# A change to a kernel

A Trainium2 kernel in raw Bass. Each change is traced through the code before it is run; then its result is given, and at the end why.

## The inputs

From the reference program:

~~~python
kernel_name = 'mk_vit_tower_d1_tok_img768_r4_e5d518'
~~~

The reference program's inputs, by name, type and shape:

~~~text
x: float32 [16, 2, 128, 128]
L0_tok_proj_w: float32 [192, 512]
L0_tok_proj_b: float32 [192]
L0_tok_pos_emb: float32 [1, 64, 192]
L0_attn_in_proj_w: float32 [768, 192]
L0_attn_conv_w: float32 [384, 1, 4]
L0_attn_conv_b: float32 [384]
L0_attn_x_proj_w: float32 [80, 384]
L0_attn_dt_proj_w: float32 [384, 48]
L0_attn_dt_proj_b: float32 [384]
L0_attn_A_log: float32 [384, 16]
L0_attn_D: float32 [384]
L0_attn_out_proj_w: float32 [192, 384]
L0_attn_alpha: float32 [384]
L0_attn_feature_gating: float32 [384]
L0_ffn_gate_w: float32 [8, 192]
L0_ffn_w1: float32 [8, 512, 192]
L0_ffn_w2: float32 [8, 192, 512]
L0_ffn_w3: float32 [8, 512, 192]
L0_ffn_ws1: float32 [512, 192]
L0_ffn_ws2: float32 [192, 512]
L0_ffn_ws3: float32 [512, 192]
~~~

## The kernel

This version passes the check below. Parts that the changes do not touch are left out, as marked.

~~~python
import numpy as np
import concourse.bass as bass
import concourse.mybir as mybir
from concourse.alu_op_type import AluOpType as ALU
from contextlib import ExitStack
F32 = mybir.dt.float32
F32R = mybir.dt.float32r
I32 = mybir.dt.int32
U32 = mybir.dt.uint32
ACT = mybir.ActivationFunctionType
AX = mybir.AxisListType
B, C_IN, IMG, PATCH = 16, 2, 128, 16
S = (IMG // PATCH) ** 2
D = 192
DA, DB = 128, D - 128
PD = C_IN * PATCH * PATCH
PK = PD // 128
T = B * S
TT = T // 128
G = 2
GT = T // G
GB = B // G
TPG = TT // G
I = 384
IC = I // 128
N = 16
R = 48
K = 4
NQ = 4
Q = N // NQ
E = 8
HID = 512
# ... lines 33 to 38 stand in the diff
def program(nc, xT_d, projT_d, projb_d, pos_d, inT_d, par_d, xpT_d, dtT_d, outT_d, gateT_d, w13T_d, w2T_d, out_d):
    ctx = ExitStack()
    with ctx:
        def sb(name, shape, dt=F32):
            return ctx.enter_context(nc.sbuf_tensor(name, shape, dt))
# ... lines 44 to 51 stand in the diff
        at = [front_at]
        def place(name, shape, dt=F32):
            size = -(-4 * int(np.prod(shape[1:])) // 32) * 32
            t = nc.alloc_sbuf_tensor_at(name, shape, dt, offset=at[0])
            at[0] += size
            return t
        projT = place("projT", [128, PK, D])
        inTa = place("inTa", [DA, 2 * I])
        inTb = place("inTb", [DB, 2 * I])
# ... lines 61 to 65 left out
        at[0] = front_at
# ... lines 67 to 70 left out
        at[0] = scan_at
# ... lines 72 to 75 left out
        states = place("states", [128, 3, NQ * GT])
        bc = place("bc", [128, 2, 2, NQ, GT])
        assert at[0] <= scan_at + 4 * (E + 1) * W13
        at[0] = scan_at
        w13 = place("w13", [128, E + 1, 3, 2 * HID], F32R)
# ... lines 81 to 84 left out
        gateTa = sb("gateTa", [DA, E])
        gateTb = sb("gateTb", [DB, E])
        w2_at = -(-nc.sbuf_base // 32) * 32
        w2 = sb("w2", [128, E + 1, HC * D])
        ident = sb("ident", [128, 128])
        ones = sb("ones", [128, 128])
        before = sb("before", [128, 128])
        iota_i = sb("iota_i", [128, SLOT_TILES], I32)
        iota = sb("iota", [128, SLOT_TILES])
# ... lines 94 to 100 stand in the diff
        rstd = sb("rstd", [128, TT])
        xnT = sb("xnT", [128, 2, T])
        ssm = sb("ssm", [R + 2 * N, G, GT])
        sg_at = -(-nc.sbuf_base // 32) * 32
        sg = sb("sg", [128, G, IC, GT])
        lg = sb("lg", [128, TT, E])
        sc = sb("sc", [128, TT, E])
        red = sb("red", [128, 4, TT])
# ... lines 109 to 115 stand in the diff
        rank = sb("rank", [128, TT, E])
        cnt = sb("cnt", [128, E])
        gt = sb("gt", [128, E * TT])
        ntile = sb("ntile", [128, E])
        tend = sb("tend", [128, E])
        base = sb("base", [128, E])
# ... lines 122 to 129 stand in the diff
        ysb = sb("ysb", [128, 2, D])
        at[0] = sg_at
        sa = place("sa", [128, 2, HID])
# ... lines 133 to 145 stand in the diff
        def state(r):
            return states[:, r, :]
        ld_x = [sem(f"ld_x{g}") for g in range(G)]
# ... lines 149 to 151 left out
        ld_w2 = sem("ld_w2")
        raw_ld = [sem(f"raw_ld{r}") for r in range(STAGE)]
        high_ok = sem("high_ok")
        low_ok = [sem(f"low_ok{half}") for half in range(2)]
# ... lines 156 to 166 left out
        xnT_ok = sem("xnT_ok")
# ... lines 168 to 184 left out
        u_ok = sem("u_ok")
        decay_free = sem("decay_free")
        state_free = sem("state_free")
        decay_ok = sem("decay_ok")
# ... lines 189 to 191 left out
        y_ok = sem("y_ok")
        op_mm = sem("op_mm")
# ... lines 194 to 199 stand in the diff
        mcum_ok = sem("mcum_ok")
        rank_mm = sem("rank_mm")
# ... lines 202 to 204 left out
        xs_ld = [sem(f"xs_ld{r}") for r in range(2)]
        xs_tr = sem("xs_tr")
# ... lines 207 to 212 left out
        hm_tr = sem("hm_tr")
        hT_ok = sem("hT_ok")
# ... lines 215 to 236 stand in the diff
            act.wait_ge(raw_ld[v % STAGE], raw_count(v))
            act.activation(w13[:, e, 2 * half, :], raw[:, v % STAGE, :], ACT.Copy).then_inc(high_ok, 1)
        def raw_count(v):
            return 16 * sum(1 + HALVES[x][1] for x in range(v % STAGE, v + 1, STAGE))
# ... lines 241 to 246 stand in the diff
        def wait(eng, signal, count):
            if not isinstance(count, int) or count > 0:
                eng.wait_ge(signal, count)
        block = ctx.enter_context(nc.Block())
        def stage_loop(eng, parts, between=None):
            def step(s, r, ends):
# ... lines 253 to 265 stand in the diff
        def _(sp):
            xT_v = xT_d.rearrange("(k p) t -> p k t", p=128)
            sp.dma_start(xT[:, :, 0:GT], xT_v[:, :, 0:GT]).then_inc(ld_x[0], 16)
            sp.dma_start(xT[:, :, GT:T], xT_v[:, :, GT:T]).then_inc(ld_x[1], 16)
            def load_half(v):
                e, half = HALVES[v]
                old = v - STAGE
                wait(sp, low_ok[old % 2], old // 2 + 1)
                if half == 0:
                    sp.dma_start(raw[:, v % STAGE, :], w13T_d[e, 0:DA, :]).then_inc(raw_ld[v % STAGE], 16)
                else:
                    for rows in (slice(0, DB), slice(DB, 128)):
                        sp.dma_start(raw[rows, v % STAGE, :], w13T_d[e, DA:D, :]).then_inc(raw_ld[v % STAGE], 16)
# ... lines 279 to 283 left out
            for g in range(G):
                sp.wait_ge(ssm_ok, g + 1)
# ... lines 286 to 288 left out
                if g == 0:
                    sp.wait_ge(patch_mm, TT)
                    sp.wait_ge(bc_st[0], 32)
                    for r in range(2):
                        load_quad(r, r)
            for e in range(E + 1):
                sp.dma_start(w2[:, e, :].rearrange("p (c d) -> p c d", c=HC),
                             w2T_d[e].rearrange("(c p) d -> p c d", p=128)).then_inc(ld_w2, 16)
            sp.wait_ge(dt_lin, IC * G)
            for v in range(STAGE):
                load_half(v)
            sp.wait_ge(bc_st[1], 32)
            with sp.Fori(0, G * Q // 2 - 1) as zz:
# ... lines 302 to 332 stand in the diff
            chain(pool.tensor_scalar(veps[:, sl], mv[:, sl, 1], EPS, 1.0, ALU.add, ALU.mult))
            pool.tensor_tensor(rstd[:, sl], veps[:, sl], neghalf[:, :], ALU.pow).then_inc(rstd_ok, 1)
        def scan_inputs(pool, g):
            with pool.Fori(0, Q // 2) as jj:
                for r in range(2):
                    pool.wait_ge(bc_ld[r], 32 * (Q // 2) * g + 32 + jj * 32)
                    for i in range(IC):
                        n = r * IC + i
                        pool.wait_ge(state_free, STEPS * g + n + 1 + jj * (2 * IC))
                        pool.tensor_tensor(
                            state(n % 3).rearrange("p (n t) -> p n t", n=NQ),
                            u[:, g, i, :].unsqueeze(1).to_broadcast([128, NQ, GT]),
                            bc[:, r, 0, :, :], ALU.mult).then_inc(dbu_ok, 1)
        @block.gpsimd
        def _(pool):
            link = [0]
            def chain(ins):
                link[0] += 1
                ins.then_inc(pool_c, 1)
                pool.wait_ge(pool_c, link[0])
            chain(pool.memset(ident[:, :], 0.0))
            pool.affine_select(out=ident[:, :], in_=ident[:, :], compare_op=ALU.not_equal, fill=1.0, base=0,
                               pattern=[[-1, 128]], channel_multiplier=1).then_inc(ident_ok, 1)
            pool.memset(neghalf[:, :], -0.5).then_inc(ident_ok, 1)
            chain(pool.memset(before[:, :], 1.0))
            pool.affine_select(out=before[:, :], in_=before[:, :], compare_op=ALU.is_gt, fill=0.0, base=0,
# ... lines 359 to 369 stand in the diff
                    pool.wait_ge(dt_ok, IC * g + i + 1)
# ... lines 371 to 381 stand in the diff
                for k in range(2):
# ... lines 383 to 403 stand in the diff
            def chain(ins):
                link[0] += 1
                ins.then_inc(act_c, 1)
                act.wait_ge(act_c, link[0])
            act.dma_start(projT[:, :, :], projT_d.rearrange("(k p) d -> p k d", p=128)).then_inc(ld_proj, 16)
            act.dma_start(projb[:, :], projb_d.partition_broadcast(128)).then_inc(ld_proj, 16)
            for half in range(2):
                act.dma_start(posb[half * S:(half + 1) * S, :], pos_d).then_inc(ld_proj, 16)
            act.dma_start(inTa[:, :], inT_d[0:DA, :]).then_inc(ld_par, 16)
            act.dma_start(inTb[:, :], inT_d[DA:D, :]).then_inc(ld_par, 16)
            act.dma_start(par[:, :, :], par_d.rearrange("(i p) n -> p i n", p=128)).then_inc(ld_par, 16)
            act.dma_start(xpT[:, :, :], xpT_d.rearrange("(i p) n -> p i n", p=128)).then_inc(ld_mid, 16)
            act.dma_start(dtT[:, :], dtT_d).then_inc(ld_mid, 16)
            act.dma_start(outT[:, :, :], outT_d.rearrange("(i p) n -> p i n", p=128)).then_inc(ld_mid, 16)
# ... lines 418 to 426 stand in the diff
            act.wait_ge(pads_ok, 1)
            for g in range(G):
                transposed_to_sbuf(act, g)
                for m in range(2 * IC):
                    n = 2 * IC * g + m
                    act.wait_ge(in_mm, n + 1)
                    if m < IC:
                        act.activation(hp[:, g, m, :, K - 1:],
                                       ps[:, 4 + n % 4, :].rearrange("p (b s) -> p b s", b=GB),
                                       ACT.Copy).then_inc(hidden_ok, 1)
                    else:
                        act.activation(sg[:, g, m - IC, :], ps[:, 4 + n % 4, :], ACT.Silu).then_inc(hidden_ok, 1)
# ... lines 439 to 456 left out
            for g in range(G):
                act.wait_ge(dt_ok, IC * (g + 1))
                with act.Fori(0, Q // 2) as jj:
                    for n in range(2 * IC):
                        r, i = n // IC, n % IC
                        act.wait_ge(decay_free, STEPS * g + n + 1 + jj * (2 * IC))
                        for q in range(NQ):
                            last = act.activation(
                                decay(n % 2)[:, q, :, 1:],
# ... lines 466 to 476 stand in the diff
                    source = xnT[:, :, 128 * s:128 * (s + 1)]
                else:
                    act.wait_ge(xs_tr, s + (1 - TT))
                    source = ps[:, 4, 0:256].rearrange("p (k n) -> p k n", k=2)
                act.activation(xs_high[:, r, :, :], source, ACT.Copy).then_inc(x_high_ok, 1)
            def silu(s, r):
                act.wait_ge(up_a, s + 1)
                wait(act, hm_ok, s - 1)
                act.activation(sa[:, r, :], ps[:, r, :], ACT.Silu).then_inc(sa_ok, 1)
            def h_copy(s, r):
                act.wait_ge(hm_tr, s + 1)
# ... lines 488 to 503 stand in the diff
            def chain(ins):
                link[0] += 1
                ins.then_inc(dve_c, 1)
                dve.wait_ge(dve_c, link[0])
            def layer_norm(n):
                tiles = range(TPG * (n % G), TPG * (n % G) + TPG)
                for t in tiles:
                    last = dve.bn_stats(stats[:, t, :], h0[:, t, :])
                chain(last)
                for t in tiles:
                    last = dve.bn_aggr(mv[:, t, :], stats[:, t, :])
                last.then_inc(aggr_ok, 1)
            def normed(n):
# ... lines 517 to 523 stand in the diff
            dve.memset(hp[:, :, :, :, 0:K - 1].rearrange("p g i b s -> p (g i b) s"), 0.0).then_inc(pads_ok, 1)
            dve.wait_ge(ld_proj, 64)
            chain(dve.tensor_tensor(posb[:, :], posb[:, :], projb[:, :], ALU.add))
            for g in range(G):
                for t in range(TPG * g, TPG * (g + 1)):
                    dve.wait_ge(patch_mm, t + 1)
                    dve.tensor_tensor(h0[:, t, :], ps[:, t % 2, 0:D], posb[:, :], ALU.add).then_inc(h0_ok, 1)
                if g:
                    normed(0)
                dve.wait_ge(h0_ok, TPG * (g + 1))
# ... lines 534 to 539 left out
            def scan_coefficients(g):
                dve.wait_ge(xp_mm, g + 1)
                dve.tensor_copy(ssm[:, g, :], ps[0:R + 2 * N, 0, :]).then_inc(ssm_ok, 1)
# ... lines 543 to 561 left out
            for i in range(IC):
                dve.tensor_scalar(diagD[:, i, :], ident[:, :], par[:, i, P_D:P_D + 1], None, ALU.mult).then_inc(diag_ok, 1)
            scan_coefficients(1)
            for g in range(G):
                for i in range(IC):
# ... lines 567 to 569 left out
                    end = dt[:, g, i, S - 1::S]
                    dve.tensor_scalar(end, end, par[:, i, P_ALPHA:P_ALPHA + 1], None, ALU.mult).then_inc(dt_ok, 1)
            dve.wait_ge(expA_ok, 1)
            dve.tensor_scalar(negA[:, :, :], negA[:, :, :], -1.0, None, ALU.mult).then_inc(negA_ok, 1)
            for g in range(G):
                with dve.Fori(0, Q // 2) as jj:
                    for n in range(2 * IC):
                        r, i = n // IC, n % IC
                        s = STEPS * g + n
                        dve.wait_ge(decay_ok, s + 1 + jj * (2 * IC))
                        dve.wait_ge(dbu_ok, s + 1 + jj * (2 * IC))
                        dve.tensor_tensor_scan(state(n % 3), decays[:, n % 2, :], state(n % 3), 0.0,
                                               ALU.mult, ALU.add).then_inc(decay_free, 1)
                        dve.wait_ge(decay_free, s + 3 + jj * (2 * IC))
                        dve.tensor_tensor(state(n % 3), state(n % 3),
                                          bc[:, r, 1, :, :].rearrange("p n t -> p (n t)"),
                                          ALU.mult).then_inc(cs_ok, 1)
            dve.wait_ge(hidden_ok, 2 * IC * G)
            for g in range(G):
                dve.wait_ge(state_free, STEPS * (g + 1) + 3)
                for i in range(IC):
                    dve.tensor_tensor(sg[:, g, i, :], ps[:, YBANK[g] + i, :], sg[:, g, i, :], ALU.mult).then_inc(yevac, 1)
                dve.wait_ge(yevac, IC * (g + 1))
                for i in range(IC):
                    end = sg[:, g, i, S - 1::S]
                    dve.tensor_scalar(end, end, par[:, i, P_FG:P_FG + 1], None, ALU.mult).then_inc(y_ok, 1)
            dve.wait_ge(xn_tr, G)
            for g in range(G):
                for t in range(TPG * g, TPG * (g + 1)):
                    dve.wait_ge(op_mm, t + 1)
                    dve.tensor_tensor(h0[:, t, :], ps[:, OBANK[t % 2], 0:D], h0[:, t, :], ALU.add).then_inc(h1_ok, 1)
                if g:
# ... lines 602 to 614 stand in the diff
            def top_two():
                dve.wait_ge(lexp_ok, 1)
                chain(dve.tensor_reduce(red[:, 1, :], sc[:, :, :], AX.X, ALU.add))
                chain(dve.reciprocal(red[:, 1, :], red[:, 1, :]))
                chain(dve.tensor_tensor(sc[:, :, :], sc[:, :, :], over_e(red[:, 1, :]), ALU.mult))
                for t in range(TT):
                    last = dve.max(m8[:, t, :], sc[:, t, :])
                chain(last)
                for t in range(TT):
                    last = dve.max_index(ix[:, t, :], m8[:, t, :], sc[:, t, :])
                chain(last)
            def one_hots():
                for k in range(2):
                    last = dve.tensor_copy(ixf[:, k, :], ix[:, :, k])
                chain(last)
                for k in range(2):
                    last = dve.tensor_tensor(hot[:, k, :, :], iota[:, 0:E].unsqueeze(1).to_broadcast([128, TT, E]),
# ... lines 632 to 634 left out
                chain(dve.tensor_tensor(msum[:, :, :], hot[:, 0, :, :], hot[:, 1, :, :], ALU.add))
                for t in range(TT):
                    ins = dve.tensor_tensor(mcum[:, t + 1, :], mcum[:, t, :], msum[:, t, :], ALU.add)
# ... lines 638 to 640 left out
                        ins.then_inc(mcum_ok, 1)
            def token_weights():
# ... lines 643 to 655 stand in the diff
                chain(dve.tensor_reduce(ntile[:, :], gt_v, AX.X, ALU.add))
# ... lines 657 to 663 stand in the diff
                    last = dve.tensor_tensor(hot[:, k, :, :], hot[:, k, :, :], rank[:, :, :], ALU.mult)
                chain(last)
                chain(dve.tensor_reduce(posf[:, :, :], hot[:, :, :, :], AX.X, ALU.add))
                dve.tensor_copy(pos_i[:, :, :], posf[:, :, :]).then_inc(pos_ok, 1)
# ... lines 668 to 677 stand in the diff
                    source = xnT[:, :, 128 * s:128 * (s + 1)]
                else:
                    source = ps[:, 4, 0:256].rearrange("p (k n) -> p k n", k=2)
                dve.tensor_tensor(xs_low[:, r, :, :], source, xs_high[:, r, :, :].bitcast(F32),
                                  ALU.subtract).then_inc(x_low_ok, 1)
            def gated(s, r):
                dve.wait_ge(up_c, s + 1)
                dve.wait_ge(sa_ok, s + 1)
# ... lines 686 to 714 stand in the diff
                g = n % G
# ... lines 716 to 726 stand in the diff
                if t % TPG == 0:
                    pe.wait_ge(ld_x[t // TPG], 16)
                if t >= 2:
                    pe.wait_ge(h0_ok, t - 1)
                for k in range(PK):
                    last = pe.matmul(ps[:, t % 2, 0:D], xT[:, k, 128 * t:128 * (t + 1)], projT[:, k, :],
                                     start=(k == 0), stop=(k == PK - 1))
                last.then_inc(patch_mm, 1)
            pe.wait_ge(ident_ok, 2)
            for g in range(G):
                transposes(g)
                pe.wait_ge(xnT_ok, 2 * (g + 1))
# ... lines 739 to 750 left out
            pe.wait_ge(xnT_ok, 2 * G)
            for g in range(G):
                pe.wait_ge(h_ok, g + 1)
                for i in range(IC):
                    last = pe.matmul(ps[0:R + 2 * N, 0, :], xpT[:, i, :], h[:, g, i, :], start=(i == 0), stop=(i == IC - 1))
                last.then_inc(xp_mm, 1)
# ... lines 757 to 763 left out
            for g in range(G):
# ... lines 765 to 767 left out
                with pe.Fori(0, Q // 2) as jj:
                    for n in range(2 * IC):
                        pe.wait_ge(cs_ok, STEPS * g + n + 1 + jj * (2 * IC))
                        for q in range(NQ):
                            last = pe.matmul(ps[:, YBANK[g] + n % IC, :], ident[:, :], state(n % 3)[:, q * GT:(q + 1) * GT],
                                             start=False, stop=True, skip_group_check=True)
                        last.then_inc(state_free, 1)
            for t in range(TT):
                g, q = t // TPG, t % TPG
                if q == 0:
                    pe.wait_ge(y_ok, IC * (g + 1))
                if t >= 2:
                    pe.wait_ge(h1_ok, t - 1)
                for i in range(IC):
# ... lines 782 to 796 stand in the diff
                pe.wait_ge(xs_ld[r], s * 8 + (16 - 8 * r - 8 * TT))
# ... lines 798 to 823 stand in the diff
                for c in range(HC):
# ... lines 825 to 854 stand in the diff
           L0_attn_alpha, L0_attn_feature_gating, L0_ffn_gate_w, L0_ffn_w1, L0_ffn_w2, L0_ffn_w3,
           L0_ffn_ws1, L0_ffn_ws2, L0_ffn_ws3):
    import concourse.bacc as bacc
    from concourse.bass_utils import run_bass_kernel_spmd
# ... lines 859 to 866 stand in the diff
        "projT": a(L0_tok_proj_w).T,
        "projb": a(L0_tok_proj_b),
        "pos": a(L0_tok_pos_emb)[0],
        "inT": a(L0_attn_in_proj_w).T,
        "params": np.concatenate([a(L0_attn_conv_w)[:, 0], col(L0_attn_conv_b), col(L0_attn_dt_proj_b),
                                  a(L0_attn_A_log), col(L0_attn_D), col(L0_attn_alpha),
                                  col(L0_attn_feature_gating)], axis=1),
        "xpT": a(L0_attn_x_proj_w).T,
        "dtT": a(L0_attn_dt_proj_w).T,
# ... lines 876 to 882 stand in the diff
    args = [nc.dram_tensor("in_" + n, laid[n].shape, F32, kind="ExternalInput").ap() for n in _ARRAYS]
    out = nc.dram_tensor("out", (T, D), F32, kind="ExternalOutput").ap()
    program(nc, *args, out)
    r = run_bass_kernel_spmd(nc, [{"in_" + n: v for n, v in laid.items()}], core_ids=[0])
    return r.results[0]["out"].reshape(B, S, D)
~~~

## The check

Each version is built for the chip and then run in the instruction-level simulator with its race detector on. The run must end, and the outputs must be finite and agree with the reference within bounds. A version can fail by a data race, a semaphore race, a deadlock, NaN or inf, wrong values, a read of memory that it has not written, or a refusal by the build. The simulator fills memory that was never written with NaN and refuses most reads of bytes that still belong to an earlier tile.

## Change 1, to the kernel above

~~~diff
--- before.py
+++ after.py
@@ -33,6 +33,8 @@
 HC = HID // 128
 SLOT_TILES = 2 * T // 128 + E
 TILES = TT + SLOT_TILES
+ROW = 2 * DA + 4
+FIRST_EXPERT, WEIGHT, TOKEN = 2 * DA, 2 * DA + 1, 2 * DA + 3
 EPS = 1e-5
 PARAMS = K + 1 + 1 + N + 1 + 1 + 1
 P_CW, P_CB, P_DTB, P_A, P_D, P_ALPHA, P_FG = 0, K, K + 1, K + 2, K + 2 + N, K + 3 + N, K + 4 + N
@@ -44,8 +46,8 @@
         def sem(name):
             return ctx.enter_context(nc.semaphore(name))
         bc_d = nc.dram_tensor("bc_scratch", [2, G * N, GT], F32).ap()
-        rows_d = nc.dram_tensor("rows_scratch", [TILES * 128, 2 * DA], F32).ap()
-        y_d = nc.dram_tensor("y_scratch", [TILES * 128, D], F32).ap()
+        rows_d = nc.dram_tensor("rows_scratch", [SLOT_TILES * 128, ROW], F32).ap()
+        sum_d = nc.dram_tensor("sum_scratch", [T + 128, D], F32).ap()
         STAGE = 3
         front_at = -(-nc.sbuf_base // 32) * 32
         sb("front_memory", [128, 3584])
@@ -94,7 +96,7 @@
         steps = sb("steps", [128, TT])
         neghalf = sb("neghalf", [128, TPG])
         h0 = sb("h0", [128, TT, D])
-        xn = sb("xn", [128, TT, 2 * DA])
+        xn = sb("xn", [128, TT, ROW])
         stats = sb("stats", [128, TT, 6])
         mv = sb("mv", [128, TT, 2])
         veps = sb("veps", [128, TT])
@@ -109,7 +111,6 @@
         m8 = sb("m8", [128, TT, 8])
         ix = sb("ix", [128, TT, 8], U32)
         ixf = sb("ixf", [128, 2, TT])
-        wk = sb("wk", [128, 2, TT])
         hot = sb("hot", [128, 2, TT, E])
         msum = sb("msum", [128, TT, E])
         mcum = sb("mcum", [128, TT + 1, E])
@@ -122,8 +123,14 @@
         posf = sb("posf", [128, 2, TT])
         pos_i = sb("pos_i", [128, 2, TT], I32)
         tcmp = sb("tcmp", [128, SLOT_TILES, E])
-        tef = sb("tef", [128, TILES])
-        te = sb("te", [128, TILES], I32)
+        tef = sb("tef", [128, SLOT_TILES])
+        te = sb("te", [128, SLOT_TILES], I32)
+        token_i = sb("token_i", [128, TT + 1], I32)
+        info = sb("info", [128, SLOT_TILES, ROW - 2 * DA])
+        chosen = sb("chosen", [128, 2, SLOT_TILES])
+        weight = sb("weight", [128, SLOT_TILES])
+        token = sb("token", [128, SLOT_TILES], I32)
+        token_r = sb("token_r", [128, 2], I32)
         xs = sb("xs", [128, 2, 2 * DA])
         xs_high = sb("xs_high", [128, 2, 2, 128], F32R)
         xs_low = sb("xs_low", [128, 2, 2, 128], F32R)
@@ -133,13 +140,10 @@
         hm = place("hm", [128, 2, HID])
         hT = place("hT", [128, 2, HC, 128])
         assert at[0] <= sg_at + 4 * G * IC * GT
-        at[0] = w2_at
-        yg = [place(f"yg{k}", [128, TT, D])[:, :, :] for k in range(3)]
-        assert at[0] <= w2_at + 4 * (E + 1) * HC * D
         xT = bc[:, :, :, :, :].rearrange("p a b q t -> p (a b q t)")[:, 0:PK * T].rearrange("p (k t) -> p k t", k=PK)
         hp = decays[:, :, :].rearrange("p r n -> p (r n)")[:, 0:G * IC * GB * (S + K - 1)].rearrange(
             "p (g i b s) -> p g i b s", g=G, i=IC, b=GB)
-        zeros = states[:, 0, 0:4 * 2 * DA]
+        zeros = states[:, 0, 0:4 * ROW].rearrange("p (s d) -> p s d", s=4)
         ps = ctx.enter_context(nc.psum_tensor("ps", [128, 8, 512], F32))
         def decay(r):
             return decays[:, r, :].rearrange("p (n b s) -> p n b s", n=NQ, b=GB)
@@ -194,6 +198,7 @@
         h1_ok = sem("h1_ok")
         zero_ok = sem("zero_ok")
         zero_st = sem("zero_st")
+        ids_ok = sem("ids_ok")
         lg_mm = sem("lg_mm")
         lmax_ok = sem("lmax_ok")
         lexp_ok = sem("lexp_ok")
@@ -215,22 +220,24 @@
         down_mm = sem("down_mm")
         ysb_ok = sem("ysb_ok")
         y_st = [sem(f"y_st{r}") for r in range(2)]
-        sh_ld = sem("sh_ld")
-        gat_ld = sem("gat_ld")
-        fin_ok = sem("fin_ok")
+        info_ld = sem("info_ld")
+        slots_ok = sem("slots_ok")
+        token_ok = sem("token_ok")
+        add_start = sem("add_start")
+        spare_st = sem("spare_st")
+        sum_st = sem("sum_st")
         out_st = sem("out_st")
         STEPS = Q * IC
         YBANK = (4, 1)
         OBANK = (0, 7)
-        RANKS = 256
         rows_v = rows_d.rearrange("(s p) d -> s p d", p=128)
-        y_v = y_d.rearrange("(s p) d -> s p d", p=128)
-        out_v = out_d.rearrange("(s p) d -> s p d", p=128)
-        HALVES = [(e, half) for e in (E, *range(E)) for half in range(2)]
+        sum_v = sum_d.rearrange("(s p) d -> s p d", p=128)
+        HALVES = [(e, half) for e in range(E + 1) for half in range(2)]
         FIRST = 4
-        BEFORE_SCATTER = 10
+        FIRST_LATE = 0
+        BEFORE_SCATTER = 8
         def halves_at(s):
-            first = FIRST + 2 * (s + 1)
+            first = FIRST + 2 * (s - FIRST_LATE)
             return range(max(first, FIRST), min(first + 2, len(HALVES)))
         def high_part(act, v):
             e, half = HALVES[v]
@@ -241,6 +248,7 @@
         def low_part(eng, v):
             e, half = HALVES[v]
             eng.wait_ge(high_ok, v + 1)
+            wait(eng, low_ok[half], v // 2)
             rows = slice(DB * half, 128)
             eng.tensor_tensor(w13[rows, e, 1 + half, :], raw[rows, v % STAGE, :],
                               w13[rows, e, 2 * half, :].bitcast(F32), ALU.subtract).then_inc(low_ok[half], 1)
@@ -253,13 +261,13 @@
                 for lag, part in parts:
                     if not ends or 0 <= s + lag < TILES:
                         part(s + lag, (r + lag) % 2)
-            for s in range(-2, TT):
+            for s in range(-2, TT + 4):
                 if between:
                     between(s)
                 step(s, s % 2, True)
-            with eng.Fori(0, (TILES - TT - 2) // 2) as j:
+            with eng.Fori(0, (TILES - TT - 6) // 2) as j:
                 for r in range(2):
-                    step(j * 2 + (r + TT), r, False)
+                    step(j * 2 + (r + TT + 4), r, False)
             for s in range(TILES - 2, TILES + 1):
                 step(s, s % 2, True)
         @block.sync
@@ -302,31 +310,36 @@
                 for r in range(2):
                     sp.wait_ge(cs_ok, zz * (2 * IC) + IC * (r + 1))
                     load_quad(zz * 2 + (r + 2), r)
-            for v in range(STAGE, len(HALVES)):
+            for v in range(STAGE, halves_at(FIRST_LATE).stop):
                 load_half(v)
             def load_rows(n, r):
-                wait(sp, xs_tr, n - 1 - TT)
-                sp.dma_start(xs[:, r, :], rows_v[n]).then_inc(xs_ld[r], 16)
-            def store_result(n, r):
+                wait(sp, xs_tr, n - 1)
+                sp.dma_start(xs[:, r, :], rows_v[n][:, 0:2 * DA]).then_inc(xs_ld[r], 16)
+            def store_shared(n):
                 sp.wait_ge(ysb_ok, n + 1)
-                sp.dma_start(y_v[n], ysb[:, r, :]).then_inc(y_st[r], 16)
-            AHEAD = 4
-            for n in range(TT - AHEAD):
-                store_result(n, n % 2)
+                sp.dma_start(sum_v[n], ysb[:, n % 2, :]).then_inc(y_st[n % 2], 16)
+            EARLY = TT // 2 + 1
+            for n in range(EARLY):
+                for v in halves_at(n + FIRST_LATE + 1):
+                    load_half(v)
+                store_shared(n)
+            for v in range(halves_at(EARLY + FIRST_LATE).stop, len(HALVES)):
+                load_half(v)
             sp.wait_ge(scat_st, 16 * 2 * TT)
-            for n in range(TT, TT + 2):
+            for n in range(2):
+                load_rows(n, n)
+            sp.dma_start(info[:, :, :], rows_v[:, :, 2 * DA:].rearrange("s p d -> p s d")).then_inc(info_ld, 16)
+            for n in range(EARLY, TT - 1):
+                store_shared(n)
+            for n in range(2, 4):
                 load_rows(n, n % 2)
-                store_result(n - AHEAD, n % 2)
-            with sp.Fori(0, SLOT_TILES // 2 - 1) as j:
+            store_shared(TT - 1)
+            with sp.Fori(0, SLOT_TILES // 2 - 2) as j:
                 for r in range(2):
-                    load_rows(j * 2 + (r + TT + 2), r)
-                    store_result(j * 2 + (r + TT + 2 - AHEAD), r)
-            for n in range(TILES - AHEAD, TILES):
-                store_result(n, n % 2)
-            for r in range(2):
-                sp.wait_ge(y_st[r], 16 * TT // 2)
-            sp.dma_start(yg[2], y_v[0:TT].rearrange("s p d -> p s d")).then_inc(sh_ld, 16)
-            sp.wait_ge(sh_ld, 16)
+                    load_rows(j * 2 + (r + 4), r)
+            sp.wait_ge(sum_st, 16 * SLOT_TILES)
+            sp.dma_start(out_d, sum_d[0:T, :]).then_inc(out_st, 16)
+            sp.wait_ge(out_st, 16)
         def inverse_deviation(pool, chain, n):
             pool.wait_ge(aggr_ok, n + 1)
             sl = slice(TPG * (n % G), TPG * (n % G) + TPG)
@@ -359,11 +372,15 @@
                                pattern=[[1, 128]], channel_multiplier=-1).then_inc(consts_ok, 1)
             pool.memset(ones[:, :], 1.0).then_inc(consts_ok, 1)
             pool.iota(iota_i[:, :], pattern=[[1, SLOT_TILES]], base=0, channel_multiplier=0).then_inc(consts_ok, 1)
-            pool.memset(zeros[:, :], 0.0).then_inc(zero_ok, 1)
+            chain(pool.iota(token_i[:, :], pattern=[[128, TT + 1]], base=0, channel_multiplier=1))
+            pool.tensor_copy(xn[:, :, TOKEN], token_i[:, 0:TT]).then_inc(ids_ok, 1)
+            chain(pool.memset(zeros[:, :, :], 0.0))
+            pool.tensor_copy(zeros[:, :, TOKEN], token_i[:, TT:TT + 1].to_broadcast([128, 4])).then_inc(zero_ok, 1)
             pool.wait_ge(ident_ok, 2)
             for g in range(G):
                 inverse_deviation(pool, chain, g)
             pool.wait_ge(zero_st, 16 * (SLOT_TILES // 4))
+            pool.wait_ge(spare_st, 16)
             pool.sem_inc(state_free, 3)
             for g in range(G):
                 for i in range(IC):
@@ -371,11 +388,13 @@
                     pool.tensor_tensor(u[:, g, i, :], dt[:, g, i, :], h[:, g, i, :], ALU.mult).then_inc(u_ok, 1)
                 pool.wait_ge(u_ok, IC * (g + 1))
                 scan_inputs(pool, g)
-            pool.wait_ge(state_free, G * STEPS + 3)
-            low_part(pool, 0)
+            for v in range(FIRST):
+                wait(pool, low_ok[(v - 1) % 2], (v + 1) // 2)
+                low_part(pool, v)
+            pool.wait_ge(low_ok[1], FIRST // 2)
             for g in range(G):
                 inverse_deviation(pool, chain, G + g)
-            for v in range(2, BEFORE_SCATTER, 2):
+            for v in range(FIRST, BEFORE_SCATTER, 2):
                 low_part(pool, v)
             pool.wait_ge(pos_ok, 1)
             for t in range(TT):
@@ -383,21 +402,31 @@
                     pool.indirect_dma_start(
                         out=rows_d, out_offset=bass.IndirectOffsetOnAxis(ap=pos_i[:, k, t:t + 1], axis=0),
                         in_=xn[:, t, :], in_offset=None).then_inc(scat_st, 16)
-            for v in range(BEFORE_SCATTER, len(HALVES), 2):
-                low_part(pool, v)
+            def add_result(n, s, r):
+                pool.tensor_copy(token_r[:, r:r + 1], token[:, n]).then_inc(token_ok, 1)
+                pool.wait_ge(ysb_ok, s + 1)
+                wait(pool, sum_st, s * 16 + 16 * -TT)
+                pool.wait_ge(token_ok, s + (1 - TT))
+                pool.sem_inc(add_start, 1)
+                pool.indirect_dma_start(
+                    out=sum_d, out_offset=bass.IndirectOffsetOnAxis(ap=token_r[:, r:r + 1], axis=0),
+                    in_=ysb[:, r, :], in_offset=None, compute_op=ALU.add).then_inc(sum_st, 16)
+            pool.wait_ge(slots_ok, 1)
             for r in range(2):
-                pool.wait_ge(y_st[r], 16 * (TILES // 2))
-            for t in range(TT):
-                for k in range(2):
-                    pool.indirect_dma_start(
-                        out=yg[k][:, t, :], out_offset=None, in_=y_d,
-                        in_offset=bass.IndirectOffsetOnAxis(ap=pos_i[:, k, t:t + 1], axis=0)).then_inc(gat_ld, 16)
+                pool.wait_ge(y_st[r], 16 * TT // 2)
+            for n in range(2):
+                add_result(slice(n, n + 1), n + TT, n)
+            with pool.Fori(1, SLOT_TILES // 2) as j:
+                for r in range(2):
+                    add_result(bass.ds(j * 2 + r, 1), j * 2 + (r + TT), r)
         def transposed_to_sbuf(act, n):
             g = n % G
             act.wait_ge(xn_tr, n + 1)
-            end = DB if n < G else 128
-            act.activation(xnT[:, 0, g * GT:(g + 1) * GT], ps[:, 2, :], ACT.Copy).then_inc(xnT_ok, 1)
-            act.activation(xnT[0:end, 1, g * GT:(g + 1) * GT], ps[0:end, 3, :], ACT.Copy).then_inc(xnT_ok, 1)
+            bank, end = (2, DB) if n < G else (4, 128)
+            act.activation(xnT[:, 0, g * GT:(g + 1) * GT], ps[:, bank, :], ACT.Copy).then_inc(xnT_ok, 1)
+            act.activation(xnT[0:end, 1, g * GT:(g + 1) * GT], ps[0:end, bank + 1, :], ACT.Copy).then_inc(xnT_ok, 1)
+            if n >= G:
+                act.wait_ge(xnT_ok, 2 * (n + 1))
         @block.scalar
         def _(act):
             link = [0]
@@ -418,9 +447,9 @@
             act.dma_start(gateTa[:, :], gateT_d[0:DA, :]).then_inc(ld_mid, 16)
             act.dma_start(gateTb[:, :], gateT_d[DA:D, :]).then_inc(ld_mid, 16)
             act.wait_ge(zero_ok, 1)
-            for z in range(SLOT_TILES // 4):
-                act.dma_start(rows_v[TT + 4 * z:TT + 4 * z + 4].rearrange("s p d -> p s d"),
-                              zeros[:, :].rearrange("p (s d) -> p s d", s=4)).then_inc(zero_st, 16)
+            for z in range(0, SLOT_TILES, 4):
+                act.dma_start(rows_v[z:z + 4].rearrange("s p d -> p s d"), zeros[:, :, :]).then_inc(zero_st, 16)
+            act.dma_start(sum_v[TT], zeros[:, 0, 0:D]).then_inc(spare_st, 16)
             def conv_silu(g):
                 act.wait_ge(conv_ok, g + 1)
                 act.activation(h[:, g, :, :], u[:, g, :, :], ACT.Silu).then_inc(h_ok, 1)
@@ -466,11 +495,12 @@
                                 dt[:, g, i, :].rearrange("p (b s) -> p b s", b=GB)[:, :, 1:], ACT.Exp,
                                 scale=negA[:, i, :].rearrange("p (j r q) -> p j r q", r=2, q=NQ)[:, jj, r, q:q + 1])
                         last.then_inc(decay_ok, 1)
-            act.wait_ge(state_free, G * STEPS + 3)
+            act.wait_ge(u_ok, IC * G)
+            act.wait_ge(decay_ok, G * STEPS)
+            act.wait_ge(state_free, STEPS + 3 + 1)
             for v in range(FIRST):
                 high_part(act, v)
-            for g in range(G):
-                transposed_to_sbuf(act, G + g)
+            transposed_to_sbuf(act, G)
             def x_high(s, r):
                 wait(act, up_c, s - 1)
                 if isinstance(s, int) and s < TT:
@@ -488,16 +518,15 @@
                 act.activation(hT[:, r, :, :], ps[:, 5, :].rearrange("p (c n) -> p c n", c=HC),
                                ACT.Copy).then_inc(hT_ok, 1)
             def between(s):
-                if s == -1:
+                if s == FIRST_LATE:
+                    act.wait_ge(state_free, G * STEPS + 3)
+                if s == 0:
+                    transposed_to_sbuf(act, G + 1)
                     act.wait_ge(lmax_ok, 1)
                     act.activation(sc[:, :, :], lg[:, :, :], ACT.Exp).then_inc(lexp_ok, 1)
                 for v in halves_at(s):
                     high_part(act, v)
-            stage_loop(act, [(2, x_high), (1, silu), (0, h_copy)], between)
-            for t in range(TT):
-                act.wait_ge(fin_ok, t + 1)
-                act.dma_start(out_v[t], h0[:, t, :]).then_inc(out_st, 16)
-            act.wait_ge(out_st, 16 * TT)
+            stage_loop(act, [(1, silu), (2, x_high), (0, h_copy)], between)
         @block.vector
         def _(dve):
             link = [0]
@@ -517,7 +546,7 @@
                 dve.wait_ge(rstd_ok, n + 1)
                 for t in range(TPG * (n % G), TPG * (n % G) + TPG):
                     if n >= G:
-                        dve.tensor_scalar(xn[:, t, D:], h0[:, t, DA:], mv[:, t, 0:1], rstd[:, t:t + 1],
+                        dve.tensor_scalar(xn[:, t, D:2 * DA], h0[:, t, DA:], mv[:, t, 0:1], rstd[:, t:t + 1],
                                           ALU.subtract, ALU.mult)
                     dve.tensor_scalar(xn[:, t, 0:D], h0[:, t, :], mv[:, t, 0:1], rstd[:, t:t + 1],
                                       ALU.subtract, ALU.mult).then_inc(xn_ok, 1)
@@ -602,13 +631,12 @@
                     normed(G)
                 dve.wait_ge(h1_ok, TPG * (g + 1))
                 layer_norm(G + g)
-            normed(G + 1)
-            for v in range(1, FIRST, 2):
-                low_part(dve, v)
             def over_e(ap):
                 return ap.unsqueeze(2).to_broadcast([128, TT, E])
+            def second_rows():
+                normed(G + 1)
             def shifted_logits():
-                dve.wait_ge(lg_mm, 1)
+                dve.wait_ge(lg_mm, G)
                 chain(dve.tensor_copy(lg[:, :, :], ps[:, 7, 0:TT * E].rearrange("p (t e) -> p t e", t=TT)))
                 chain(dve.tensor_reduce(red[:, 0, :], lg[:, :, :], AX.X, ALU.max))
                 dve.tensor_tensor(lg[:, :, :], lg[:, :, :], over_e(red[:, 0, :]), ALU.subtract).then_inc(lmax_ok, 1)
@@ -643,13 +671,15 @@
                 chain(dve.tensor_tensor(red[:, 2, :], m8[:, :, 0], m8[:, :, 1], ALU.add))
                 chain(dve.tensor_scalar(red[:, 2, :], red[:, 2, :], 1e-20, None, ALU.add))
                 chain(dve.reciprocal(red[:, 2, :], red[:, 2, :]))
+                dve.wait_ge(ids_ok, 1)
+                dve.tensor_copy(xn[:, :, FIRST_EXPERT], ixf[:, 0, :])
                 for k in range(2):
-                    last = dve.tensor_tensor(wk[:, k, :], m8[:, :, k], red[:, 2, :], ALU.mult)
+                    last = dve.tensor_tensor(xn[:, :, WEIGHT + k], m8[:, :, k], red[:, 2, :], ALU.mult)
                 chain(last)
             def tile_counts():
                 dve.wait_ge(rank_mm, 1)
-                dve.tensor_copy(rank[:, :, :], ps[:, 7, RANKS:RANKS + TT * E].rearrange("p (t e) -> p t e", t=TT))
-                chain(dve.tensor_copy(cnt[:, :], ps[:, 7, RANKS + TT * E:RANKS + (TT + 1) * E]))
+                dve.tensor_copy(rank[:, :, :], ps[:, 4, 0:TT * E].rearrange("p (t e) -> p t e", t=TT))
+                chain(dve.tensor_copy(cnt[:, :], ps[:, 4, TT * E:(TT + 1) * E]))
                 gt_v = gt[:, :].rearrange("p (e k) -> p e k", k=TT)
                 chain(dve.tensor_tensor(gt_v, cnt[:, :].unsqueeze(2).to_broadcast([128, E, TT]),
                                         steps[:, :].unsqueeze(1).to_broadcast([128, E, TT]), ALU.is_gt))
@@ -657,7 +687,7 @@
                 chain(dve.tensor_tensor_scan(tend[:, :], ones[:, 0:E], ntile[:, :], 0.0, ALU.mult, ALU.add))
                 chain(dve.tensor_tensor(base[:, :], tend[:, :], ntile[:, :], ALU.subtract))
             def slots():
-                chain(dve.tensor_scalar(base[:, :], base[:, :], float(TT), 128.0, ALU.add, ALU.mult))
+                chain(dve.tensor_scalar(base[:, :], base[:, :], 128.0, None, ALU.mult))
                 chain(dve.tensor_tensor(rank[:, :, :], rank[:, :, :],
                                         base[:, :].unsqueeze(1).to_broadcast([128, TT, E]), ALU.add))
                 for k in range(2):
@@ -668,10 +698,22 @@
             def tile_experts():
                 chain(dve.tensor_tensor(tcmp[:, :, :], iota[:, :].unsqueeze(2).to_broadcast([128, SLOT_TILES, E]),
                                         tend[:, :].unsqueeze(1).to_broadcast([128, SLOT_TILES, E]), ALU.is_ge))
-                dve.memset(tef[:, 0:TT], float(E))
-                chain(dve.tensor_reduce(tef[:, TT:], tcmp[:, :, :], AX.X, ALU.add))
-                chain(dve.tensor_scalar(tef[:, TT:], tef[:, TT:], float(E - 1), None, ALU.min))
+                chain(dve.tensor_reduce(tef[:, :], tcmp[:, :, :], AX.X, ALU.add))
+                chain(dve.tensor_scalar(tef[:, :], tef[:, :], float(E - 1), None, ALU.min))
                 dve.tensor_copy(te[:, :], tef[:, :]).then_inc(te_ok, 1)
+            def slot_weights():
+                dve.wait_ge(info_ld, 16)
+                dve.tensor_copy(token[:, :], info[:, :, TOKEN - 2 * DA])
+                for k, same in enumerate((ALU.is_equal, ALU.not_equal)):
+                    last = dve.tensor_tensor(chosen[:, k, :], info[:, :, FIRST_EXPERT - 2 * DA], tef[:, :], same)
+                chain(last)
+                for k in range(2):
+                    last = dve.tensor_tensor(chosen[:, k, :], chosen[:, k, :], info[:, :, WEIGHT + k - 2 * DA], ALU.mult)
+                chain(last)
+                dve.tensor_tensor(weight[:, :], chosen[:, 0, :], chosen[:, 1, :], ALU.add).then_inc(slots_ok, 1)
+                dve.wait_ge(slots_ok, 1)
+                for r in range(2):
+                    dve.wait_ge(y_st[r], 16 * TT // 2)
             def x_low(s, r):
                 dve.wait_ge(x_high_ok, s + 1)
                 if isinstance(s, int) and s < TT:
@@ -686,29 +728,23 @@
                 dve.tensor_tensor(hm[:, r, :], ps[:, 2 + r, :], sa[:, r, :], ALU.mult).then_inc(hm_ok, 1)
             def result(s, r):
                 dve.wait_ge(down_mm, s + 1)
-                if isinstance(s, int):
+                if isinstance(s, int) and s < TT:
                     wait(dve, y_st[r], 16 * (s // 2))
-                else:
-                    dve.wait_ge(y_st[r], s * 8 - 8 * r)
-                dve.tensor_copy(ysb[:, r, :], ps[:, 6 + r, 0:D]).then_inc(ysb_ok, 1)
+                    dve.tensor_tensor(ysb[:, r, :], ps[:, 6 + r, 0:D], h0[:, s, :], ALU.add).then_inc(ysb_ok, 1)
+                    return
+                if not isinstance(s, int) or s >= TT + 2:
+                    dve.wait_ge(sum_st, s * 16 + -16 * (TT + 1))
+                n = slice(s - TT, s - TT + 1) if isinstance(s, int) else bass.ds(s + -TT, 1)
+                dve.tensor_tensor(ysb[:, r, :], ps[:, 6 + r, 0:D], weight[:, n].to_broadcast([128, D]),
+                                  ALU.mult).then_inc(ysb_ok, 1)
             def between(s):
-                for stage in {-2: (shifted_logits,), -1: (top_two,), 0: (one_hots,), 1: (token_weights, tile_counts),
-                              2: (slots,), 3: (tile_experts,)}.get(s, ()):
+                for stage in {-1: (second_rows,), 0: (shifted_logits, top_two), 1: (one_hots,), 2: (token_weights, tile_counts),
+                              3: (slots,), 4: (tile_experts,), TT + 1: (slot_weights,)}.get(s, ()):
                     stage()
                 for v in halves_at(s):
-                    if v % 2:
+                    if v % 2 or v >= BEFORE_SCATTER:
                         low_part(dve, v)
-            stage_loop(dve, [(2, x_low), (1, gated), (-1, result)], between)
-            dve.wait_ge(sh_ld, 16)
-            chain(dve.tensor_tensor(h0[:, :, :], h0[:, :, :], yg[2], ALU.add))
-            dve.wait_ge(gat_ld, 16 * 2 * TT)
-            for t in range(TT):
-                last = dve.scalar_tensor_tensor(h0[:, t, :], yg[0][:, t, :], wk[:, 0, t:t + 1], h0[:, t, :],
-                                                ALU.mult, ALU.add)
-            chain(last)
-            for t in range(TT):
-                dve.scalar_tensor_tensor(h0[:, t, :], yg[1][:, t, :], wk[:, 1, t:t + 1], h0[:, t, :],
-                                         ALU.mult, ALU.add).then_inc(fin_ok, 1)
+            stage_loop(dve, [(1, gated), (2, x_low), (-1, result)], between)
         @block.tensor
         def _(pe):
             def transposes(n):
@@ -716,11 +752,11 @@
                 pe.wait_ge(xn_ok, TPG * (n + 1))
                 if n:
                     pe.wait_ge(xnT_ok, 2 * n)
+                bank, end = (2, DB) if n < G else (4, 128)
                 for q in range(TPG):
                     t = TPG * g + q
-                    pe.transpose(ps[:, 2, 128 * q:128 * (q + 1)], xn[:, t, 0:DA], ident[:, :])
-                    end = DB if n < G else 128
-                    last = pe.transpose(ps[0:end, 3, 128 * q:128 * (q + 1)], xn[:, t, DA:DA + end], ident[:, :])
+                    pe.transpose(ps[:, bank, 128 * q:128 * (q + 1)], xn[:, t, 0:DA], ident[:, :])
+                    last = pe.transpose(ps[0:end, bank + 1, 128 * q:128 * (q + 1)], xn[:, t, DA:DA + end], ident[:, :])
                 last.then_inc(xn_tr, 1)
             pe.wait_ge(ld_proj, 64)
             for t in range(TT):
@@ -782,15 +818,15 @@
                     last = pe.matmul(ps[:, OBANK[t % 2], 0:D], sg[:, g, i, 128 * q:128 * (q + 1)], outT[:, i, :],
                                      start=(i == 0), stop=(i == IC - 1))
                 last.then_inc(op_mm, 1)
-            for g in range(G):
+            pe.wait_ge(h1_ok, TT)
+            def rows_and_logits(g):
                 transposes(G + g)
-            pe.wait_ge(h1_ok, TT)
-            pe.wait_ge(xnT_ok, 4 * G)
-            for t in range(TT):
-                o = ps[:, 7, t * E:(t + 1) * E]
-                pe.matmul(o, xnT[:, 0, 128 * t:128 * (t + 1)], gateTa[:, :], start=True, stop=False)
-                last = pe.matmul(o, xnT[0:DB, 1, 128 * t:128 * (t + 1)], gateTb[:, :], start=False, stop=True)
-            last.then_inc(lg_mm, 1)
+                pe.wait_ge(xnT_ok, 2 * (G + g + 1))
+                for t in range(TPG * g, TPG * (g + 1)):
+                    o = ps[:, 7, t * E:(t + 1) * E]
+                    pe.matmul(o, xnT[:, 0, 128 * t:128 * (t + 1)], gateTa[:, :], start=True, stop=False)
+                    last = pe.matmul(o, xnT[0:DB, 1, 128 * t:128 * (t + 1)], gateTb[:, :], start=False, stop=True)
+                last.then_inc(lg_mm, 1)
             def x_transposes(s, r):
                 if isinstance(s, int) and s < TT:
                     return
@@ -798,26 +834,25 @@
                 pe.wait_ge(x_low_ok, s)
                 pe.transpose(ps[:, 4, 0:128], xs[:, r, 0:DA], ident[:, :])
                 pe.transpose(ps[:, 4, 128:256], xs[:, r, DA:], ident[:, :]).then_inc(xs_tr, 1)
-            routed = [False]
-            def expert(s):
-                if not routed[0]:
-                    return E
-                return pe.value_load(te[0:1, s:s + 1] if isinstance(s, int) else te[0:1, bass.ds(s, 1)],
-                                     min_val=0, max_val=E)
+            def expert(weights, s):
+                if isinstance(s, int) and s < TT:
+                    return weights[:, 0]
+                n = slice(s - TT, s - TT + 1) if isinstance(s, int) else bass.ds(s + -TT, 1)
+                return weights[:, 1:E + 1][:, pe.value_load(te[0:1, n], min_val=0, max_val=E - 1)]
             def up(s, r):
-                e = expert(s)
+                we = expert(w13, s)
                 pe.wait_ge(x_low_ok, s + 1)
                 wait(pe, hm_ok, s - 1)
                 high, low = xs_high[:, r, :, :], xs_low[:, r, :, :]
                 for c, done in ((0, up_a), (1, up_c)):
                     o = ps[:, 2 * c + r, :]
-                    wh, wl, we = (w13[:, e, k, c * HID:(c + 1) * HID] for k in range(3))
+                    wh, wl, ends = (we[:, k, c * HID:(c + 1) * HID] for k in range(3))
                     pe.matmul(o, high[:, 0, :], wh, start=True, stop=False)
                     pe.matmul(o, high[:, 0, :], wl, start=False, stop=False)
                     pe.matmul(o, low[:, 0, :], wh, start=False, stop=False)
                     pe.matmul(o, low[:, 0, :], wl, start=False, stop=False)
-                    pe.matmul(o, high[:, 1, :], we, start=False, stop=False)
-                    pe.matmul(o, low[:, 1, :], we, start=False, stop=True).then_inc(done, 1)
+                    pe.matmul(o, high[:, 1, :], ends, start=False, stop=False)
+                    pe.matmul(o, low[:, 1, :], ends, start=False, stop=True).then_inc(done, 1)
             def h_transposes(s, r):
                 pe.wait_ge(hm_ok, s + 1)
                 wait(pe, hT_ok, s)
@@ -825,30 +860,33 @@
                     last = pe.transpose(ps[:, 5, 128 * c:128 * (c + 1)], hm[:, r, 128 * c:128 * (c + 1)], ident[:, :])
                 last.then_inc(hm_tr, 1)
             def down(s, r):
-                e = expert(s)
+                we = expert(w2, s)
                 pe.wait_ge(hT_ok, s + 1)
                 wait(pe, ysb_ok, s - 1)
                 for c in range(HC):
-                    last = pe.matmul(ps[:, 6 + r, 0:D], hT[:, r, c, :], w2[:, e, c * D:(c + 1) * D],
+                    last = pe.matmul(ps[:, 6 + r, 0:D], hT[:, r, c, :], we[:, c * D:(c + 1) * D],
                                      start=(c == 0), stop=(c == HC - 1))
                 last.then_inc(down_mm, 1)
             def between(s):
-                if s == 1:
+                if s == -2:
+                    rows_and_logits(0)
+                    pe.wait_ge(ld_w2, 16 * (E + 1))
+                    for half in range(2):
+                        pe.wait_ge(low_ok[half], 1)
+                if s == 0:
+                    rows_and_logits(1)
+                if s == 2:
                     pe.wait_ge(mcum_ok, 1)
                     pe.wait_ge(consts_ok, 3)
-                    o = ps[:, 7, RANKS:RANKS + (TT + 1) * E]
+                    o = ps[:, 4, 0:(TT + 1) * E]
                     pe.matmul(o, ones[:, :], mcum[:, :, :].rearrange("p t e -> p (t e)"), start=True, stop=True)
                     pe.matmul(o[:, 0:TT * E], before[:, :], msum[:, :, :].rearrange("p t e -> p (t e)"),
                               start=False, stop=True, skip_group_check=True).then_inc(rank_mm, 1)
-                if s == TT - 2:
+                if s == TT - 1:
                     pe.wait_ge(te_ok, 1)
                     for half in range(2):
                         pe.wait_ge(low_ok[half], E + 1)
-                    routed[0] = True
-            pe.wait_ge(ld_w2, 16 * (E + 1))
-            for half in range(2):
-                pe.wait_ge(low_ok[half], 1)
-            stage_loop(pe, [(2, x_transposes), (1, up), (0, h_transposes), (-1, down)], between)
+            stage_loop(pe, [(1, up), (2, x_transposes), (0, h_transposes), (-1, down)], between)
 _ARRAYS = ("xT", "projT", "projb", "pos", "inT", "params", "xpT", "dtT", "outT", "gateT", "w13T", "w2T")
 def kernel(x, L0_tok_proj_w, L0_tok_proj_b, L0_tok_pos_emb, L0_attn_in_proj_w, L0_attn_conv_w, L0_attn_conv_b,
            L0_attn_x_proj_w, L0_attn_dt_proj_w, L0_attn_dt_proj_b, L0_attn_A_log, L0_attn_D, L0_attn_out_proj_w,
@@ -859,8 +897,8 @@
     a = np.asarray
     col = lambda v: a(v).reshape(I, 1)
     side = IMG // PATCH
-    w1 = np.concatenate([a(L0_ffn_w1), a(L0_ffn_ws1)[None]]).transpose(0, 2, 1)
-    w3 = np.concatenate([a(L0_ffn_w3), a(L0_ffn_ws3)[None]]).transpose(0, 2, 1)
+    w1 = np.concatenate([a(L0_ffn_ws1)[None], a(L0_ffn_w1)]).transpose(0, 2, 1)
+    w3 = np.concatenate([a(L0_ffn_ws3)[None], a(L0_ffn_w3)]).transpose(0, 2, 1)
     laid = {
         "xT": (a(x).reshape(B, C_IN, side, PATCH, side, PATCH).transpose(0, 1, 2, 4, 3, 5)
                .reshape(T, PD).T),
@@ -876,7 +914,7 @@
         "outT": a(L0_attn_out_proj_w).T,
         "gateT": a(L0_ffn_gate_w).T,
         "w13T": np.concatenate([w1, w3], axis=2),
-        "w2T": np.concatenate([a(L0_ffn_w2), a(L0_ffn_ws2)[None]]).transpose(0, 2, 1),
+        "w2T": np.concatenate([a(L0_ffn_ws2)[None], a(L0_ffn_w2)]).transpose(0, 2, 1),
     }
     laid = {n: np.ascontiguousarray(v) for n, v in laid.items()}
     nc = bacc.Bacc("TRN2", target_bir_lowering=False, num_devices=1)
~~~

### Trace

1. Diff, hunk by hunk.
 - `ROW`=260, columns 256..259; `rows_d` is [3072, 260] without the shared tiles; `sum_d` is [1152, 192].
 - `xn` widens; `wk`, `yg` go; `token_i`, `info`, `chosen`, `weight`, `token`, `token_r` come; `zeros` becomes 4×260.
 - New semaphores; `HALVES` runs in e order, shared weights at e=0; `halves_at` is shifted; `low_part` gets a wait.
 - Stage loop: 12 unrolled trips, then `Fori` of 9.
 - SP: interleaved loads and stores, `info`, one final copy.
 - Pool: ids, `spare_st`, early low parts, `add_result` accumulating DMAs.
 - ACT: earlier high parts, transposes read banks 4/5.
 - DVE: stages moved, `slot_weights`, weighted `result`.
 - PE: logits split, ranks in bank 4, `expert` takes views.
 - Host: w1, w3, w2 put shared first.

2. Constants: TT=8, G=2, TPG=4, IC=3, STEPS=12, SLOT_TILES=24, TILES=32. Python trips are s=-2..11, `Fori` covers 12..29, the tail 30..32. Lag 2 reaches 31 at s=29 and lag -1 reaches 31 at s=32. TT+4 is even, so parity holds. Every tile is visited once.

3. `halves_at(0)` is 4,5; s=6 gives 16,17; s=7 is empty. SP loads through 5, then 6..15 in the five EARLY trips, then 16,17. Pool takes low parts 0..3, 4 and 6; DVE takes 5, 7 and 8..17. Can two engines increment `low_ok[half]` unordered? `wait(eng, low_ok[half], v // 2)` serialises them: v=8 waits for four even ones, pool's 6 included. No semaphore race there.

4. Do loads and stores deadlock? `load_half(8)` needs low part 5 (DVE, s=0); `load_half(9)` needs pool's 6. These follow `store_shared(0)`, made by DVE at step 1, while DVE wants half 8 at between(2). For s=6, halves 16,17 follow `store_shared(4)`, from DVE step 5. Each wait looks backwards.

5. Early `w13` writes replace a wait for `state_free` 27 by `u_ok` 6, `decay_ok` 24 and `state_free` 16. v=0..3 covers e=0,1, the first 24576 bytes from scan_at. The buffers there are in left-out lines. `states` (24576) and `bc` (32768) are placed after them, and the printed assert bounds their end at 110592 bytes; 53248 remain before `states`, so the early writes can reach neither if those lines use the whole remainder. The waits fit dt and h: pool's reads end by `u_ok`, ACT's by `decay_ok`, and 16 = 3+13 means PE has begun g=1 beyond its opening matmuls. Which buffers lie first is not printed. The later halves come only after `act.wait_ge(state_free, G * STEPS + 3)`.

6. Transposes in banks 4/5: g=0's scan sums there were evacuated before `y_ok`, which PE waited for. Transposes(3) at between(0) wait `xnT_ok` 6; PE then waits 8, so ACT is finished before `h_transposes(0)` writes bank 5. Does ACT reach that point? Its step -1 `silu(0)` needs `up(0)`, which needs x_low(0) from DVE step -2, and `low_ok` from pool. PE's `xn_ok` 16 comes from DVE between(-1), fed by pool's inverse_deviation. No cycle.

7. Bank 7: logits for both groups come before down(1) at PE step 2. That down waits `hT_ok` 2, through `hm_ok` 2, from DVE step 0, after `shifted_logits` copied bank 7. Earlier odd out-projection tiles are closed by `pe.wait_ge(h1_ok, TT)`.

8. Bank 4 ranks at between(2): DVE reads them at its between(2). x_transposes(8) comes at PE step 6 and waits `x_low_ok` 8, from DVE step 5. Counts occupy columns 64..71, matching the reads.

9. Pipeline reorder at step s: up(s+1) needs x_low(s+1) from DVE step s-1; x_high(s+2) waits `up_c` s+1, so `xs_high[r]` is free. h_transposes(s) needs gated(s) from step s-1; down(s-1) needs result(s-3). All producers precede.

10. Row traffic. Pool waits for `zero_st` 96 before the scatters. SP waits 256 on `scat_st` before loading rows or `info`. `load_rows(2)` needs `xs_tr` 1, `load_rows(3)` needs 2; x_transposes(9) at PE step 7 needs only load 1, already issued. x_transposes(10) at step 8 needs load 2, issued after `store_shared(6)`, from step 7. `store_shared(7)` follows load 3 and needs step 8. The loop gives n=4..23. `xs_ld` values 16,16,32 match.

11. `slot_weights` at DVE between(9) waits `info_ld` and `y_st` 64 each; result(7) was made at step 8, so the eighth store can run. result(8) and (9) then find ysb free; result(10) waits `sum_st` 16, and (11) 32.

12. `add_result`: s=8 waits nothing on `sum_st`, s=9 waits 16. The copy into `token_r[r]` for s follows the wait of s-1, which proves add s-2 finished. An accumulating DMA reads then writes its destination unguarded, by the Trainium skill's DMA page, and duplicates in one DMA lose additions. Adds are serial; within a tile an expert's tokens are distinct, and padding carries 1024+p, distinct by partition. Base rows are stored (`y_st`) and the spare tile zeroed (`spare_st`) first. Fori 1..11 gives n=2..23. SP's 16·24 matches all adds.

13. Values: base now omits TT, matching `rows_d`. First choice equal to `tef` selects weight 0, otherwise weight 1; padding weights are 0. Residual enters through h0 in the shared result. `weights[:, 1:E+1]` offsets by the shared slot; `value_load` is bounded by E-1. Host concatenations agree.

14. First writes: TOKEN columns by pool, ordered by `ids_ok` into DVE and by `pos_ok` back to pool; iota and memset are chained, which the GPSIMD page's warning about cores requires. zeros is complete at `zero_ok`, and pool waits both zero DMAs before freeing states. `info` reads rows fully initialised by zero tiles.

15. Legality: pool touches only SBUF; the accumulate DMA is on GpSimd, where the DMA page puts it. DVE `result` has one PSUM operand. `add_start` has no waiter, so it cannot block. New SBUF is below 1 KiB; the full total cannot be formed from printed lines.

16. No printed line yields a fault. The riskiest access is the early high part over the scan region, closed by the `u_ok`, `decay_ok` and `state_free` 16 waits if dt and h lie first; next are the accumulating adds, closed by the `sum_st` wait. The forecast is a pass.

Verdict before the run: it passes the check (chance of passing: 79 in 100).

### Result

The version passed the check.

## Why change 1 passed

A near version deadlocked:

~~~text
DeadlockException: Deadlock detected!
simulate(): machine quiescent with 8 timeline(s) still parked — deadlock:
  Core 0: SP waits for DVE, DVE waits for ACT, ACT waits for PE, PE waits for SP.
  The program has branches, so an instruction said to be still to come may never run.
  Core 0: SP is stuck at I-197 (DMACopy, kernel.py:319): ysb_ok (Sem176) is 7 and must be >= 8. DVE I-1666 (TensorTensor, kernel.py:727) would add 1, but comes 2 instructions after I-1663, where DVE is stuck; 6 more instructions would add to it.
[cut]
~~~

From that version to this one (the hunks that bear on the fault; 7 others are left out):

~~~diff
--- before.py
+++ after.py
@@ -329,10 +330,13 @@
                 load_rows(n, n)
             sp.dma_start(info[:, :, :], rows_v[:, :, 2 * DA:].rearrange("s p d -> p s d")).then_inc(info_ld, 16)
-            for n in range(EARLY, TT):
+            for n in range(EARLY, TT - 1):
                 store_shared(n)
-            with sp.Fori(0, SLOT_TILES // 2 - 1) as j:
+            for n in range(2, 4):
+                load_rows(n, n % 2)
+            store_shared(TT - 1)
+            with sp.Fori(0, SLOT_TILES // 2 - 2) as j:
                 for r in range(2):
-                    load_rows(j * 2 + (r + 2), r)
-            sp.wait_ge(sum_st, 16 * (1 + SLOT_TILES))
+                    load_rows(j * 2 + (r + 4), r)
+            sp.wait_ge(sum_st, 16 * SLOT_TILES)
             sp.dma_start(out_d, sum_d[0:T, :]).then_inc(out_st, 16)
             sp.wait_ge(out_st, 16)
~~~

The riskiest place is SP's one in-order stream of waits, which mixes shared stores with row loads. In each stage-loop trip PE runs `x_transposes(s + 2)` before `down(s - 1)`. At s=8 it needs the load of slot 2 (tile 10) before it can run `down(7)`, and `result(7)` needs `down(7)`.

The near version put every remaining store before that load: `for n in range(EARLY, TT): store_shared(n)`. So `store_shared(7)` waited for `ysb_ok` 8, and the load that PE needed stood behind it. The message fits: SP is held with `ysb_ok` at 7 of 8. DVE waits for ACT, likely in `x_low(10)`; ACT waits for PE, likely in `x_high(10)` on `xs_tr`; PE waits for SP, likely on `xs_ld`.

This version stops the stores at `range(EARLY, TT - 1)`, issues `load_rows(n, n % 2)` for n=2 and 3, and only then calls `store_shared(TT - 1)`. Those loads wait for `xs_tr` 1 and 2, which `x_transposes(8)` and `x_transposes(9)` give at PE trips 6 and 7. `store_shared(6)` needs `result(6)` of trip 7. Every wait points back to an earlier trip.

The deciding rule comes from the code: a wait on SP holds everything after it. The message confirms the cycle.

On a chip. No chip run of this version is shown, and a pass in the simulator leaves that open.

The trace in hindsight. The forecast was right. Step 10 decided it: "load 2, issued after `store_shared(6)`, from step 7" and "`store_shared(7)` follows load 3 and needs step 8" are the order whose reversal hung the near version. It did not spell out that `x_transposes(10)` precedes `down(7)` in the same PE trip, and step 16 ranked another place as riskiest. Two details are false, and neither bears on the forecast. Step 1 counts 12 unrolled trips, but `range(-2, TT + 4)` gives 14, as the s=-2..11 of step 2 shows. Step 14 says that the GPSIMD page's warning requires the chained iota and memset, but that warning concerns partitions that a different core wrote. Here every operand starts at partition 0 and spans all 128 partitions, so each core touches only what it wrote itself. Step 5 rested on the left-out buffer placements, and step 16 repeats that condition as "if dt and h lie first". The pass settles that doubt for the simulator: no race was reported there. Step 15's full SBUF total was left open, and the build accepted it.

To carry over. When one queue interleaves loads that a pipeline needs with stores of that pipeline's results, take each store's wait and check that no load still behind it is needed, on any engine in the chain, before that result is made.
